# A change to a kernel

A Trainium2 kernel in raw Bass. Each change is traced through the code before it is run; then its result is given, and at the end why.

## The inputs

From the reference program:

~~~python
kernel_name = 'mk_decoder_postln_d1_seqx_r2_31b922'
~~~

The reference program's inputs, by name, type and shape:

~~~text
x: float32 [16, 224, 512]
ctx_2048: float32 [16, 750, 1024]
mask_BxS2_if0: int32 [16, 750]
L0_attn_norm_w: float32 [512]
L0_attn_in_proj_w: float32 [2048, 512]
L0_attn_conv_w: float32 [1024, 4]
L0_attn_conv_b: float32 [1024]
L0_attn_x_proj_w: float32 [64, 1024]
L0_attn_dt_proj_w: float32 [1024, 32]
L0_attn_dt_proj_b: float32 [1024]
L0_attn_A_log: float32 [1024, 16]
L0_attn_Dp: float32 [1024]
L0_attn_out_proj_w: float32 [512, 1024]
L0_xattn_W_in: float32 [512, 512]
L0_xattn_b_in: float32 [512]
L0_xattn_g_res: float32 [512]
L0_xattn_g_init: float32 [1024]
L0_ffn_Wr: float32 [512, 8]
L0_ffn_W1: float32 [8, 512, 2048]
L0_ffn_W2: float32 [8, 2048, 512]
~~~

## The kernel

This version passes the check below. Parts that the changes do not touch are left out, as marked.

~~~python
def build_decoder(nc, t):
    from contextlib import ExitStack
    import concourse.bass as bass
    from concourse import mybir
    fp32, fp32r, i32 = mybir.dt.float32, mybir.dt.float32r, mybir.dt.int32
    ALU, ACT, AX = mybir.AluOpType, mybir.ActivationFunctionType, mybir.AxisListType.X
    NB, L, D = t["x"].shape
    P = 128
    H = L // 2
    DC = D // P
    DI = t["w_out"].shape[0]
    KB = DI // P
    PAIRS = KB // 2
    NS = t["a_log"].shape[1] // KB
    R = t["w_dt"].shape[0] - 1
    DCTX = t["ctx"].shape[2]
    PL = t["patch_lens"].shape[1]
    E, _, F = t["w1"].shape
    CAP = NB * L // E
    CM = CAP // H
    FK = F // P
    GF = 4
    NG = FK // GF
    ROW = D + 4
    QN = 4
# ... lines 26 to 35 left out
    LAST = NB - 1
    EXP_SET, LN_SET, SILU_SET = "natural_log_exp_and_others", "natural_log", "silu_and_others"
    ctx = ExitStack()
    with ctx:
        def sb(name, shape, dt=fp32):
            return ctx.enter_context(nc.sbuf_tensor(name, shape, dt))
        def sem(name):
            return ctx.enter_context(nc.semaphore(name))
# ... lines 44 to 62 left out
        ident, ones = const(P), const(P)
        before = const(H)
# ... lines 65 to 68 left out
        token0, s_iota = const(2 * NB).rearrange("p (b h) -> p b h", b=NB), const(2)
# ... lines 70 to 74 left out
        def part(n):
            at[0] += n
            return small[:, at[0] - n:at[0]]
# ... lines 78 to 80 left out
        norm_w, g_res = part(DC), part(DC)
        g_bc = sb("g_bc", [H, D])
        wr = sb("wr_sb", [P, DC, E])
# ... lines 84 to 92 stand in the diff
        lg = sb("lg", [H, 2, 2, E])
        rt = sb("rt", [H, 4, 2])
        slot_i = sb("slot_i", [H, 2], i32)
# ... lines 96 to 98 left out
        with nc.sbuf_tensor("arena", [P, size[0]], fp32) as arena:
            pass
        DIGITS = -(-PL // H) * NB * (L // 16 + 16)
        with nc.sbuf_tensor("up_to_rows", [P, plan["x_res"][0]], fp32), nc.sbuf_tensor("digits", [P, DIGITS], fp32) as digits:
# ... lines 103 to 112 left out
        gate = flat("gate").rearrange("p (w k l) -> p w k l", w=2, k=KB)
# ... lines 114 to 118 left out
        w_out = flat("w_out").rearrange("p (k d) -> p k d", k=KB)
# ... lines 120 to 124 left out
        hT = flat("hT").rearrange("p (h c l) -> p h c l", h=2, c=DC)
# ... lines 126 to 133 left out
        w1, w1_hi, w1_lo, w2, w2_hi, w2_lo = [[] for _ in range(6)]
        EARLY = 0
        NW = DC * GF * P
        for g in range(NG):
            with nc.sbuf_tensor(f"weights{g}", [P, 2 * NW], fp32) as as_loaded:
# ... lines 139 to 144 left out
        xe_hi, xe_lo = [moe(f"xe_{part}", DC * CAP).rearrange("p (c n) -> p c n", c=DC) for part in ("hi", "lo")]
        HR = 4
        h_hi, h_lo = [moe(f"hidden_{part}", HR * CAP).rearrange("p (f n) -> p f n", f=HR) for part in ("hi", "lo")]
        xrow = [moe(f"xrow{k}", CM * ROW).rearrange("p (m d) -> p m d", m=CM) for k in range(2)]
# ... lines 149 to 151 left out
        r32 = lambda ap: ap.bitcast(fp32r)
# ... lines 153 to 163 left out
        pl_w = arena[0:NB, plan["u"][0]:plan["u"][0] + PL]
        ring = ctx.enter_context(nc.psum_tensor("ring", [P, 2, 1024], fp32))
        yb = [ctx.enter_context(nc.psum_tensor(f"y{i}", [P, 512], fp32)) for i in range(2)]
# ... lines 167 to 172 stand in the diff
        out_rows = t["out"].rearrange("b l d -> (b l) d")
        s_cst, s_small, s_win, s_winz, s_wx, s_wrest, s_pl, s_bidx, s_digit, s_rows, s_prefill = map(sem, (
            "cst_loaded", "small_loaded", "w_in_loaded", "w_in_z_loaded", "w_x_loaded", "rest_loaded", "patch_lens_loaded", "numbers_ready",
            "digit_step", "masks_stored", "slots_prefilled"))
        s_pat, s_plstep, s_mask, s_wxi, s_wz, s_wxa, s_a0, s_aneg = map(sem, (
# ... lines 178 to 180 left out
        w_full = [sem(f"work_full{k}") for k in range(4)]
# ... lines 182 to 187 left out
        decay_ready, u_ready, scan_done, p_ready, pooled_ready, sum_done, y_done, skip_ready, multiplied, y_plain = map(sem, (
# ... lines 189 to 192 left out
        mv_step, n1_step, n2_step, normed, token_set, hx_ready, out0_ready, out0_stored = map(sem, (
            "moments_step", "norm1_step", "norm2_step", "rows_normalised", "token_set", "hx_ready", "out0_ready", "out0_stored"))
        rt_step, ex_ready, scattered = map(sem, ("router_step", "router_exp_ready", "rows_scattered"))
        row_loaded = [sem("row_loaded0"), sem("row_loaded1")]
        w_loaded = [sem(f"weights_loaded{g}") for g in range(NG)]
        w_hi, w1_split, w2_split = map(sem, ("weights_hi", "w1_split", "w2_split"))
        t_full, t_hi, t_split, h_full, hid_hi, hid_split, h_used, o_full, o_copied, b_full, o_free = map(sem, (
# ... lines 200 to 205 stand in the diff
                eng.wait_ge(s, value)
# ... lines 207 to 211 left out
        PE_AT = {"xi0.0": 0, "xi0.1": 0.01, "xi1.0": 0.02, "xi1.1": 1, "xi2.0": 1.01, "xi2.1": 1.02, "tx0": 4, "tx1": 4.01,
# ... lines 213 to 217 left out
        ACT_AT = {"norm2.0": 1, "tap0": 3, "drop0": 3.01, "norm2.1": 4, "tap1": 4.01, "tap2": 4.02, "tx0": 5, "tx1": 5.01,
                  "drop1": 6, "sq0": 7, "tap3": 8, "sq1": 9, "skip1": 9.01, "exp": 11, "silu": 11.01, "hx0": 12, "xp": 14,
                  "skip2": 15, "sp0": 16, "t0": 17, "sp1": 18, "z0": 19, "depool": 21, "z1": 23, "hx1": 23.01, "z2": 24,
                  "t1": 24.01, "sp2": 25, "skip3": 26, "z3": 27, "square": 27.01, "sp3": 28, "logs": 30, "skip0": 31}
        DVE_AT = {"norm21.0": 1, "norm21.1": 1.01, "norm21.2": 2, "conv0.1": 3, "conv0.2": 3.01, "conv0.3": 3.02,
# ... lines 223 to 229 left out
        POOL_AT = {"delta1": 4, "delta2": 4.01, "delta3": 12, "scatter": 24, "ctx": 30, "delta0": 32, "xn": 32.01}
        in_order = lambda names: {name: k for k, name in enumerate(names.split())}
        PE_FIRST = in_order("""xi0.0 xi0.1 xi1.0 xi1.1 xi2.0 xi2.1 xi3.0 xi3.1 counts z0.0 z0.1 xp dt0 dt1 dt2 dt3 ssq z1.0 z1.1 z2.0
                               z2.1 z3.0 z3.1 plain""")
# ... lines 234 to 245 stand in the diff
        AHEAD = {"ssq": 2, "xi0": 1, "xi1": 1, "xi2": 1, "xi3": 1, "xp": 1, "dt0": 1, "dt1": 1, "dt2": 1, "dt3": 1,
                 "z0": 1, "z1": 1, "z2": 1, "z3": 1,
                 "plug": -1, "out0": -1, "out1": -1, "t0": -1, "t1": -1, "xatt0": -1, "xatt1": -1,
                 "tx0": -2, "tx1": -2, "rt": -2, "rank": -2}
        FULL0, FIRST = 2, -2
        bank_of = {n: k for k, names in enumerate(BANKS) for n in names}
# ... lines 252 to 260 stand in the diff
        def job(step, name):
            k = bank_of[name]
            if isinstance(step, int):
                k = next(k for k in range(4) if name in jobs_of[step][k])
                return k, base_of[step][k] + jobs_of[step][k].index(name)
            m = len(BANKS[k])
            return k, step * m + (base_of[FULL0][k] + BANKS[k].index(name) - FULL0 * m)
# ... lines 268 to 305 left out
        def woven(side, main, scan, after=None):
# ... lines 307 to 316 left out
        def together(at, *parts):
            due = [next(part, None) for part in parts]
            while any(due):
                first = min((i for i, name in enumerate(due) if name), key=lambda i: at[due[i]])
                yield at[due[first]]
                due[first] = next(parts[first], None)
# ... lines 323 to 325 left out
        def _(sp):
# ... lines 327 to 397 left out
            def load_rows(e, par):
                sp.dma_start(xrow[par][0:H], xe_dram.rearrange("(e m q) d -> e q m d", q=H, m=CM)[e]
                             ).then_inc(row_loaded[par], 16)
# ... lines 401 to 412 left out
            sp.wait_ge(sum_done, NB * SLOTS)
            sp.wait_ge(out0_stored, NB * 32 - 32)
            for g in range(EARLY):
# ... lines 416 to 422 stand in the diff
            load_expert(1, 1)
# ... lines 424 to 430 left out
        def _(act):
# ... lines 432 to 454 left out
            def routed_rows(e, h):
# ... lines 456 to 459 left out
                nc.scalar.activation(v[:, 3:4], v[:, 2:3], ACT.Exp, scale=-0.5).then_inc(n2_step, 1)
                nc.scalar.activation(v[:, 4:5], v[:, 0:1], ACT.Copy, scale=-1.0).then_inc(n2_step, 1)
                act.wait_ge(n2_step, n + 3)
                nc.scalar.activation(v[:, 5:6], v[:, 4:5], ACT.Copy, scale=v[:, 3:4]).then_inc(n2_step, 1)
                nc.scalar.activation(v[:, 6:7], v[:, 1:2], ACT.Ln, scale=1.0 + 1e-5, bias=eps_sq[0:H]).then_inc(n2_step, 1)
# ... lines 465 to 472 stand in the diff
                v = ln[:, 2 + h]
                act.wait_ge(n2_step, e * 14 + (7 * h + 7))
                nc.scalar.activation(hx[0:H, h], r[0:H, h], ACT.Identity, scale=v[:, 7:8], bias=v[:, 8:9]).then_inc(out0_ready, 1)
                act.wait_ge(out0_ready, e * 2 + (h + 1))
                act.dma_start(out_rows[bass.ds(e * L + h * H, H), :], hx[0:H, h]).then_inc(out0_stored, 16)
# ... lines 478 to 505 left out
            def context_squares(e, j):
                if j == 0:
                    act.wait_ge(ctx_loaded, e * 16 + 16)
                for half in (1, 0):
                    nc.scalar.activation(ctxt[0:H, j, D:2 * D], ctxt[0:H, j, half * D:half * D + D], ACT.Square,
                                         accum_out=cs[:, j, half:half + 1]).then_inc(ctx_step, 1)
                    act.wait_ge(ctx_step, e * 11 + (4 * j + 2 - half))
                nc.scalar.activation(cs[:, j, 2:3], cs[:, j, 0:1], ACT.Identity, bias=cs[:, j, 1:2]).then_inc(ctx_step, 1)
                act.wait_ge(ctx_step, e * 11 + (4 * j + 3))
                nc.scalar.activation(cs[:, j, 3:4], cs[:, j, 2:3], ACT.Ln, scale=1.0 / DCTX, bias=eps[0:H]).then_inc(ctx_step, 1)
# ... lines 516 to 559 left out
            def z_copied(b, par, j):
                if j == 0 and stages(b)[3]:
                    k, n = job(b, "out1")
# ... lines 563 to 568 stand in the diff
                first = isinstance(b, int) and b == -1
                def weights():
                    yield "w_z"
# ... lines 572 to 582 stand in the diff
                        yield f"tx{h}"
                        rows_transposed(b, f"tx{h}", h)
                    yield "exp"
# ... lines 586 to 594 stand in the diff
                        yield f"tap{j}"
                        last_tap(b, par, j)
                def silus():
                    yield "silu"
                    gates(b, par)
                def channels():
# ... lines 601 to 604 left out
                def steps():
# ... lines 606 to 608 left out
                def gate_inputs():
# ... lines 610 to 612 left out
                def residuals():
# ... lines 614 to 616 left out
                def context():
# ... lines 618 to 629 stand in the diff
                    if scan and pro:
                        k, n = job(b, "z3")
                        act.wait_ge(w_full[k], n + 1)
                    nc.scalar.activation(squared(b), xT, ACT.Square).then_inc(sq_ready, 1)
                def skips():
# ... lines 635 to 637 left out
                def first_skip():
                    yield "skip0"
                    skip_columns(nxt, 1 - par, 0)
# ... lines 641 to 650 stand in the diff
                    if s - 2 in POOLED:
# ... lines 652 to 658 left out
                    for i in range(QN):
                        n = k * NS + q * QN + i
                        last = nc.scalar.activation(decays[s % 2][:, i * L:(i + 1) * L], delta[:, k, :], ACT.Exp,
                                                    scale=a_neg[:, n:n + 1])
                    last.then_inc(decay_ready, 1)
                woven(side(b, par), main, stages(b)[2])
# ... lines 665 to 674 stand in the diff
                act.wait_ge(me_step, e * (2 * CM) + (2 * m + 1))
                nc.scalar.activation(mln[:, 3:4], mln[:, 2:3], ACT.Exp, scale=-0.5).then_inc(me_step, 1)
            def copy_results(e):
                for c in (0, 2):
                    act.wait_ge(o_full, e * DC + (c + 1))
                    if c == 0 and (not isinstance(e, int) or e > 0):
                        act.wait_ge(b_full, e * CM)
                    nc.scalar.activation(oT[:, c, :], o_bank[c][:, 0:CAP], ACT.Copy).then_inc(o_copied, 1)
# ... lines 683 to 689 stand in the diff
                if later:
                    copy_results(e - 1)
                for f in range(FK):
# ... lines 693 to 699 left out
                    nc.scalar.activation(r32(h_hi[:, f % HR, :]), h_bank[f % 2][:, 0:CAP], ACT.Relu).then_inc(hid_hi, 1)
                    g = f // GF + 2
                    if f % GF in (1, 2) and not (last and g >= NG):
                        split_weights(e + g // NG, g % NG, f % GF - 1)
                    if later and 2 <= f < 2 + CM:
# ... lines 705 to 712 stand in the diff
            expert(0)
# ... lines 714 to 717 left out
            for m in range(CM):
# ... lines 719 to 724 stand in the diff
                pool.wait_ge(sp_ready, tt * 2 + (j // 2 + 1))
                nc.gpsimd.tensor_tensor(w1p[:, k], w1p[:, k], corr, ALU.subtract).then_inc(dl_step, 1)
# ... lines 727 to 733 left out
            def side(b, par):
                pre, pro, scan, epi, tail = stages(b)
                nxt, e, e2 = b + 1, b - 1, b - 2
# ... lines 737 to 743 left out
                def scatter():
                    yield "scatter"
                    pool.wait_ge(rt_step, e2 * 13 + 13)
                    job_copied(pool, b, "rank")
                    pool.wait_ge(normed, e2 * 2 + 2)
                    pool.wait_ge(token_set, e2 + 1)
                    apart(pool)
# ... lines 751 to 757 stand in the diff
                    pool.wait_ge(ctx_step, e * 11 + 8)
                    if isinstance(b, int) and b == 1:
                        pool.wait_ge(s_wrest, 16 * 6)
                    v = ctxt[0:H, :, 0:D]
                    nc.gpsimd.tensor_tensor(v, v, g_bc[:].unsqueeze(1).to_broadcast([H, 2, D]), ALU.mult).then_inc(ctx_ready, 1)
                def next_rows():
                    yield "xn"
                    pool.wait_ge(rinv_ready, b + 3)
                    if pro:
                        k, n = job(b, "z3")
# ... lines 768 to 774 stand in the diff
                    k, q = s // Q, s % Q
                    need(pool, sum_done, b * SLOTS + s - UB + 1)
                    if isinstance(b, int) and b == 0 and s == 0:
# ... lines 778 to 811 left out
        def _(dve):
# ... lines 813 to 855 left out
            def moments(e, k, h, step_of, name, piece):
                n = e * 8 + 2 * k
                yield f"{piece}.1"
                job_copied(dve, step_of, name)
                nc.vector.bn_stats(st[:], r[0:H, h]).then_inc(mv_step, 1)
                yield f"{piece}.2"
# ... lines 862 to 874 stand in the diff
                    dve.wait_ge(gate_ready, b + 1)
                v = gate[:, par, 2 * j:2 * j + 2, :]
                nc.vector.tensor_tensor(v, v, yb[j % 2][:, 0:2 * L].rearrange("p (k l) -> p k l", k=2), ALU.mult).then_inc(y_done, 1)
# ... lines 878 to 905 left out
            def best_expert(b, e2, n):
# ... lines 907 to 925 left out
                nc.vector.tensor_tensor(lg[:, 0], logits, best, ALU.subtract).then_inc(free, 1)
            def chance(e2, n):
                yield "chance.0"
                dve.wait_ge(ex_ready, e2 + 1)
# ... lines 930 to 937 stand in the diff
                both = lambda i: bank[0:H, i * 2 * E:(i + 1) * 2 * E].rearrange("p (h e) -> p h e", h=2)
                own, place = both(2), bank[0:H, 6 * E:6 * E + 4].rearrange("p (i h) -> p i h", i=2)
                nc.vector.tensor_tensor(own, onehot[:], both(0), ALU.mult).then_inc(rt_step, 1)
                nc.vector.tensor_copy(before_n[:], bank[0:H, 2 * E:3 * E]).then_inc(rt_step, 1)
                yield "slots.1"
                dve.wait_ge(rt_step, n + 9)
                nc.vector.tensor_reduce(place[:, 0], own, AX, ALU.add).then_inc(rt_step, 1)
                yield "slots.2"
                dve.wait_ge(rt_step, n + 11)
                nc.vector.tensor_scalar(place[:, 1], place[:, 0], float(CAP), NO_SLOT, ALU.is_ge, ALU.mult).then_inc(rt_step, 1)
                nc.vector.tensor_tensor(rt[:, 3, :], place[:, 0], rt[:, 1, :], ALU.add).then_inc(rt_step, 1)
                yield "slots.3"
                dve.wait_ge(rt_step, n + 13)
                nc.vector.tensor_tensor(slot_i[:], place[:, 1], rt[:, 3, :], ALU.add).then_inc(free, 1)
            def patches(b, e):
                bank, free = job_full(dve, b, "plug")
                dve.wait_ge(g_exp, e + 1)
                for c in range(2):
# ... lines 956 to 961 stand in the diff
                n = e2 * 13
                first = isinstance(b, int) and b == -1
                def last_gate():
                    yield "gate3"
                    gated(e, 1 - par, PAIRS - 1)
                def gates():
                    for j in range(PAIRS - 1):
                        yield f"gate{j}"
# ... lines 970 to 975 stand in the diff
                def routing():
                    yield from best_expert(b, e2, n)
                    yield from chance(e2, n)
                    yield from slots_of(b, n)
                def residuals():
# ... lines 981 to 990 left out
                def context_weights():
                    yield "w_xa"
                    dve.wait_ge(s_wrest, 16 * 6)
                    for c in range(DC):
                        nc.vector.tensor_scalar(w_xa[:, c, :], w_xa[:, c, :], g_res[:, c:c + 1], None, ALU.mult).then_inc(s_wxa, 1)
# ... lines 996 to 1003 stand in the diff
                    q = s % Q
# ... lines 1005 to 1021 left out
                woven(side(b, par), main, stages(b)[2], product)
# ... lines 1023 to 1043 stand in the diff
                    dve.wait_ge(o_full, e * DC + (c + 1))
                    if c == 1 and (not isinstance(e, int) or e > 0):
                        dve.wait_ge(b_full, e * CM)
                    nc.vector.tensor_copy(oT[:, c, :], o_bank[c][:, 0:CAP]).then_inc(o_copied, 1)
# ... lines 1048 to 1063 left out
            def expert(e, par, last=False):
# ... lines 1065 to 1067 left out
                for f in range(FK):
# ... lines 1069 to 1078 left out
                    if f % GF in (2, 3) and not (last and g >= NG):
# ... lines 1080 to 1087 stand in the diff
            expert(0, 0)
# ... lines 1089 to 1099 left out
        @block.tensor
# ... lines 1101 to 1108 stand in the diff
                bank, full = start_job(step, name)
                for c in range(DC):
                    last = nc.tensor.transpose(bank[:, c * H:(c + 1) * H], src[:, c * P:(c + 1) * P], ident[0:H, 0:H])
                last.then_inc(full, 1)
# ... lines 1113 to 1129 left out
            def dt_project(step, j):
                bank, full = start_job(step, f"dt{j}")
                job_copied(pe, step, "xp")
                for i in range(2):
# ... lines 1134 to 1152 stand in the diff
                if isinstance(b, int) and b == 1:
                    pe.wait_ge(s_wxa, DC)
                bank, full = start_job(b, f"xatt{h}")
# ... lines 1156 to 1164 left out
                for c in range(h + 1):
                    rows = H + (c == 0)
                    last = nc.tensor.matmul(o, decay[0:rows, c, h * H:(h + 1) * H], ctxt[0:rows, c, 0:D], start=False, stop=(c == h))
                last.then_inc(full, 1)
            def patches_to_here(b, e):
                bank, full = start_job(b, "plug")
                if e == 0:
                    pe.wait_ge(s_mask, 16)
                for c in range(2):
# ... lines 1174 to 1187 stand in the diff
                cols = bank[0:H, 0:3 * E].rearrange("p (i e) -> p i e", i=3)
                nc.tensor.matmul(cols, ident[0:H, 0:H], before_n[:].unsqueeze(1).to_broadcast([H, 3, E]), start=True, stop=False)
# ... lines 1190 to 1192 left out
            def channels(b, nxt, par):
                bank, full = start_job(b, "xp")
# ... lines 1195 to 1200 left out
                last.then_inc(full, 1)
            def squares(b):
                bank, full = start_job(b, "ssq")
                pe.wait_ge(sq_ready, b + 3)
# ... lines 1205 to 1210 stand in the diff
                def inputs():
                    for j in range(PAIRS):
                        yield from in_project(b, f"xi{j}", j, 0)
                def gate_inputs():
# ... lines 1215 to 1231 left out
                def steps():
                    yield "xp"
                    channels(b, nxt, par)
                    for j in range(PAIRS):
# ... lines 1236 to 1252 stand in the diff
                def context():
# ... lines 1254 to 1257 left out
                    for h in range(2):
                        yield from cross(b, h)
# ... lines 1260 to 1267 stand in the diff
                    k, q = s // Q, s % Q
# ... lines 1269 to 1318 left out
            def rows_back(e, m):
                if m == 0:
                    pe.wait_ge(o_copied, e * DC + DC)
                if m >= 2:
                    pe.wait_ge(o_free, e * CM + (m - 1))
                for c in range(DC):
# ... lines 1325 to 1337 stand in the diff
                for m in range(CM):
# ... lines 1339 to 1359 left out
def kernel(**inputs):
# ... lines 1361 to 1365 left out
    NB, L, D = g["x"].shape
    P, H, E, R = 128, L // 2, g["L0_ffn_Wr"].shape[1], g["L0_attn_dt_proj_w"].shape[1]
# ... lines 1368 to 1372 left out
    rows = np.arange(H)
# ... lines 1374 to 1411 left out
~~~

## The check

Each version is built for the chip and then run in the instruction-level simulator with its race detector on. The run must end, and the outputs must be finite and agree with the reference within bounds. A version can fail by a data race, a semaphore race, a deadlock, NaN or inf, wrong values, a read of memory that it has not written, or a refusal by the build. The simulator fills memory that was never written with NaN and refuses most reads of bytes that still belong to an earlier tile.

## Change 1, to the kernel above

~~~diff
--- before.py
+++ after.py
@@ -84,9 +84,11 @@
         rinv = sb("rinv", [P, 2, L])
         dbl = sb("dbl", [3 * R, L])
         x2e = sb("x2e", [H, 2, ROW])
+        x2e_last = sb("x2e_last", [H, 2, ROW])
         decay = sb("decay", [H + 1, 2, L])
         mask = sb("mask", [H, 2, NB])
         st = sb("st", [H, 6])
+        routed = lambda e2: x2e_last if e2 == LAST else x2e
         ln = sb("ln", [H, 4, 9])
         cs = sb("cs", [H, 2, 5])
         onehot = sb("onehot", [H, 2, E])
@@ -167,6 +169,7 @@
         wb = [ctx.enter_context(nc.psum_tensor(f"work{i}", [P, 512], fp32)) for i in range(2)]
         o_bank = [ring[:, 0, 0:512], ring[:, 0, 512:1024], ring[:, 1, 0:512], ring[:, 1, 512:1024]]
         job_bank, h_bank, t_bank = wb + yb, wb, yb
+        turned_in = lambda e, m: (t_bank + h_bank)[m] if isinstance(e, int) and e == 0 else t_bank[m % 2]
         bc_dram = dram("bc_rows", (2, 2 * NS, L))
         mask_dram = dram("mask_rows", (L, NB))
         xe_dram = dram("expert_rows", (E * CAP, ROW))
@@ -200,6 +203,8 @@
             "xeT_full", "xeT_hi", "xeT_split", "hidden_full", "hidden_hi", "hidden_split", "hidden_used", "o_full", "o_copied", "rows_back", "o_free"))
         mm_step, me_step, ids_ready = map(sem, ("moe_moments_step", "moe_rstd_step", "ids_ready"))
         out_scattered = [sem("out_scattered0"), sem("out_scattered1")]
+        last_clear = sem("last_rows_cleared")
+        first_rows = [sem(f"first_rows{m}") for m in range(CM)]
         wait_kept = sem("wait_kept")
         def need(eng, s, value):
             if not isinstance(value, int) or value > 0:
@@ -234,12 +239,25 @@
         ACT_FIRST = in_order("""w_z tap0 tap1 tap2 tap3 silu z0 square xp sp0 sp1 sp2 sp3 z1 logs skip0 z2 z3""")
         DVE_FIRST = in_order("""conv0.1 conv0.2 conv0.3 conv1.1 conv1.2 conv1.3 conv2.1 conv2.2 conv2.3 conv3.1
                                 conv3.2 conv3.3 counted corr0 corr1 corr2 corr3""")
-        PE_DRAIN = in_order("""out0.0 out0.1 tx0 plug out0.2 out0.3 out1.0 out1.1 out1.2 out1.3 tx1 rt t0 rank t1 xatt0.0 xatt0.1
-                               xatt0.2 xatt1.0 xatt1.1 xatt1.2""")
-        ACT_DRAIN = in_order("""norm2.0 drop0 tx0 norm2.1 drop1 sq0 sq1 depool tx1 hx0 t0 hx1 t1 exp""")
-        DVE_DRAIN = in_order("""norm21.0 gate3 norm21.1 norm21.2 res0.0 patches res0.1 res0.2 res1.0 res1.1 res1.2 best.0
-                                best.1 best.2 best.3 best.4 chance.0 chance.1 slots.0 slots.1 slots.2 slots.3 norm20.0 norm20.1
-                                norm20.2""")
+        PE_LAST = {"tx0": 4, "tx1": 4.01, "rt": 4.02, "out0.0": 6, "out0.1": 7, "out0.2": 7.01, "out0.3": 7.02, "out1.0": 7.03,
+                   "out1.1": 7.04, "out1.2": 9, "out1.3": 9.01, "t0": 11.5, "rank": 12.2, "t1": 14, "plug": 14.5, "xatt0.0": 17,
+                   "xatt0.1": 17.5, "xatt0.2": 18.5, "xatt1.0": 18.6, "xatt1.1": 19, "xatt1.2": 20, "last0.0": 24, "last1.0": 25,
+                   "last0.1": 26, "last1.1": 27, "last0.2": 29, "last1.2": 30, "next0": 30.01}
+        ACT_LAST = {"norm2.0": 1, "drop0": 3, "norm2.1": 4, "tx0": 5, "tx1": 5.01, "drop1": 6, "sq0": 7, "sq1": 9, "skip1": 9.01,
+                    "hx0": 10.5, "exp": 11, "silu": 11.01, "t0": 12, "hx1": 13, "t1": 14.5, "skip2": 15, "depool": 15.5,
+                    "next2.0": 22, "drop_next0": 23, "next2.1": 24, "drop_next1": 25, "skip3": 26, "sq_next0": 28, "sq_next1": 29}
+        DVE_LAST = {"norm21.0": 1, "norm21.1": 1.01, "norm21.2": 2, "gate3": 5, "best.0": 6, "best.1": 6.01, "best.2": 7, "best.3": 7.01, "best.4": 7.02, "res0.0": 9, "res0.1": 9.01,
+                    "res0.2": 9.02, "res1.0": 11, "res1.1": 11.01, "res1.2": 11.02, "chance.0": 12, "chance.1": 12.01, "gate0": 13,
+                    "slots.0": 13.01, "slots.1": 13.02, "slots.2": 14, "slots.3": 14.01, "patches": 17, "norm20.0": 20,
+                    "norm20.1": 20.01, "norm20.2": 20.02, "last1.0": 22, "last1.1": 22.01, "last1.2": 22.02, "gate1": 24, "gate2": 29}
+        POOL_LAST = {"delta1": 4, "delta2": 4.01, "ctx": 11, "delta3": 12, "scatter": 16}
+        PE_DRAIN = in_order("""plug out0.3 tx0 tx1 out1.3 rt t0 xatt0.0 rank t1 xatt0.1 xatt0.2 xatt1.0 xatt1.1 xatt1.2""")
+        ACT_DRAIN = in_order("""tx0 depool tx1 hx0 t0 hx1 exp t1 w1_hi""")
+        ACT_END = in_order("""norm2.0 drop0 w2_hi tx0 norm2.1 tx1 exp drop1""")
+        DVE_DRAIN = in_order("""gate3 patches res0.0 res0.1 res0.2 res1.0 res1.1 res1.2 best.0 best.1 best.2 best.3 best.4
+                                chance.0 chance.1 slots.0 slots.1 slots.2 slots.3 norm20.0 norm20.1 norm20.2 w1_lo""")
+        DVE_END = in_order("""norm21.0 norm21.1 norm21.2 w2_lo best.0 best.1 best.2 best.3 best.4 chance.0 chance.1
+                              slots.0 slots.1 slots.2 slots.3""")
         POOL_DRAIN = in_order("""ctx scatter""")
         FIRST_PART = lambda at, job: at[job if job in at else job + ".0"]
         BANKS = tuple(tuple(sorted((j for j in JOB_BANK if JOB_BANK[j] == k), key=lambda j: FIRST_PART(PE_AT, j))) for k in range(4))
@@ -252,9 +270,9 @@
         jobs_of = {s: [[n for n in names if 0 <= s + AHEAD[n] < NB] for names in BANKS] for s in range(FIRST, NB + 2)}
         first_jobs = sorted(sum(jobs_of[-1], []), key=lambda j: FIRST_PART(PE_FIRST, j))
         jobs_of[-1] = [first_jobs[k::4] for k in range(4)]
-        for s in (NB, NB + 1):
-            last_jobs = sorted(sum(jobs_of[s], []), key=lambda j: FIRST_PART(PE_DRAIN, j))
-            jobs_of[s] = [last_jobs[k::4] for k in range(4)]
+        jobs_of[LAST] = [sorted(names, key=lambda j: FIRST_PART(PE_LAST, j)) for names in jobs_of[LAST]]
+        jobs_of[NB] = [["out0", "t0", "xatt0"], ["out1", "t1", "xatt1"], ["tx0", "plug", "rt"], ["tx1", "rank"]]
+        jobs_of[NB + 1] = [["rt"], ["rank"], ["tx1"], ["tx0"]]
         base_of = {FIRST: [0] * len(BANKS)}
         for s in range(FIRST, NB + 2):
             base_of[s + 1] = [n + len(names) for n, names in zip(base_of[s], jobs_of[s])]
@@ -416,7 +434,8 @@
                 load_weights(0, g)
             sp.wait_ge(scattered, NB * 32)
             sp.wait_ge(out0_stored, NB * 32)
-            load_rows(0, 0)
+            for m in range(CM):
+                sp.dma_start(xrow[0][0:H, m], xe_dram[m * H:(m + 1) * H]).then_inc(first_rows[m], 16)
             for g in range(EARLY, NG):
                 load_weights(0, g)
             load_rows(1, 1)
@@ -465,8 +484,11 @@
                 act.wait_ge(n2_step, n + 5)
                 nc.scalar.activation(v[:, 7:8], v[:, 6:7], ACT.Exp, scale=-0.5).then_inc(n2_step, 1)
                 if h == 0:
-                    need(act, scattered, e * 32)
-                nc.scalar.activation(x2e[:, h, 0:D], r[0:H, h], ACT.Identity, scale=v[:, 3:4], bias=v[:, 5:6]).then_inc(normed, 1)
+                    if e == LAST:
+                        act.wait_ge(last_clear, 1)
+                    else:
+                        need(act, scattered, e * 32)
+                nc.scalar.activation(routed(e)[:, h, 0:D], r[0:H, h], ACT.Identity, scale=v[:, 3:4], bias=v[:, 5:6]).then_inc(normed, 1)
                 act.wait_ge(n2_step, n + 6)
                 nc.scalar.activation(v[:, 8:9], v[:, 4:5], ACT.Copy, scale=v[:, 7:8]).then_inc(n2_step, 1)
             def dropped_rows(e, h):
@@ -563,6 +585,10 @@
                     act.wait_ge(w_full[k], n + 1)
                 bank, free = job_full(act, b, f"z{j}")
                 nc.scalar.activation(gate[:, 1 - par, 2 * j:2 * j + 2, :], bank[:, 0:2 * L], ACT.Copy).then_inc(free, 1)
+            def split_weights(e, g, k):
+                if k == 0:
+                    act.wait_ge(w_loaded[g], e * 32 + 32)
+                nc.scalar.activation(r32((w1_hi, w2_hi)[k][g]), (w1, w2)[k][g], ACT.Copy).then_inc(w_hi, 1)
             def side(b, par):
                 pre, pro, scan, epi, tail = stages(b)
                 nxt, e, e2 = b + 1, b - 1, b - 2
@@ -572,11 +598,11 @@
                     act.wait_ge(s_winz, 16 * DC)
                     for c in range(DC):
                         nc.scalar.activation(w_in[:, c, DI:2 * DI], w_in[:, c, DI:2 * DI], ACT.Copy, scale=norm_w[:, c:c + 1]).then_inc(s_wz, 1)
-                def rows():
+                def rows(name, e2):
                     for h in range(2):
-                        yield f"norm2.{h}"
+                        yield f"{name}{h}"
                         routed_rows(e2, h)
-                    nc.scalar.activation(x2e[:, :, D + 1], token0[0:H, bass.ds(e2, 1), :].rearrange("p o h -> p (o h)"), ACT.Copy
+                    nc.scalar.activation(routed(e2)[:, :, D + 1], token0[0:H, bass.ds(e2, 1), :].rearrange("p o h -> p (o h)"), ACT.Copy
                                          ).then_inc(token_set, 1)
                 def routing():
                     for h in range(2):
@@ -586,9 +612,9 @@
                     job_copied(act, b, "rt")
                     apart(act)
                     nc.scalar.activation(lg[:, 1], lg[:, 0], ACT.Exp).then_inc(ex_ready, 1)
-                def dropped():
+                def dropped(name, e2):
                     for h in range(2):
-                        yield f"drop{h}"
+                        yield f"{name}{h}"
                         dropped_rows(e2, h)
                 def taps():
                     for j in range(PAIRS):
@@ -618,12 +644,16 @@
                     for h in range(2):
                         yield f"t{h}"
                         rows_transposed(b, f"t{h}", h)
+                def context_rows(name, e):
+                    for j in range(2):
+                        yield f"{name}{j}"
+                        context_squares(e, j)
                 def depool():
-                    for j in range(2):
-                        yield f"sq{j}"
-                        context_squares(e, j)
                     yield "depool"
                     depool_weights(b, e)
+                def expert_weights():
+                    yield ("w1_hi", "w2_hi")[b - NB]
+                    split_weights(0, 0, b - NB)
                 def next_rows():
                     yield "square"
                     act.wait_ge(xT_loaded, (b + 2) * 16 + 16)
@@ -641,10 +671,13 @@
                 def logarithms():
                     yield "logs"
                     logs(b)
-                return together(ACT_FIRST if first else ACT_DRAIN if not scan and not pre else ACT_AT, *(part() for part, there in (
-                    (rows, tail), (routing, tail), (dropped, tail), (taps, pro), (silus, pro or scan), (channels, pro), (steps, pro),
-                    (gate_inputs, pro), (residuals, epi), (context, epi), (depool, epi), (next_rows, pre), (logarithms, pre or pro),
-                    (weights, first), (skips, scan), (first_skip, pro)) if there))
+                return together(ACT_FIRST if first else ACT_LAST if b == LAST else ACT_DRAIN if b == NB else ACT_END if b == NB + 1 else ACT_AT, *(part() for part, there in (
+                    (lambda: rows("norm2.", e2), tail and b != NB), (lambda: rows("next2.", e), b == LAST), (routing, tail),
+                    (lambda: dropped("drop", e2), tail and b != NB), (lambda: dropped("drop_next", e), b == LAST),
+                    (taps, pro), (silus, pro or scan), (channels, pro), (steps, pro), (gate_inputs, pro), (residuals, epi),
+                    (context, epi), (lambda: context_rows("sq", e), epi and b != NB), (lambda: context_rows("sq_next", b), b == LAST),
+                    (depool, epi), (next_rows, pre), (logarithms, pre or pro), (weights, first), (skips, scan), (first_skip, pro),
+                    (expert_weights, b >= NB)) if there))
             def body(b, par):
                 def main(s):
                     k, q = s // Q, s % Q
@@ -665,10 +698,6 @@
                 if isinstance(b, int) and b == 1:
                     act.wait_ge(s_prefill, 16)
             run_steps(act, body)
-            def split_weights(e, g, k):
-                if k == 0:
-                    act.wait_ge(w_loaded[g], e * 32 + 32)
-                nc.scalar.activation(r32((w1_hi, w2_hi)[k][g]), (w1, w2)[k][g], ACT.Copy).then_inc(w_hi, 1)
             def norm3(e, m):
                 act.wait_ge(mm_step, e * (3 * CM) + (3 * m + 2))
                 nc.scalar.activation(mln[:, 2:3], mln[:, 1:2], ACT.Ln, bias=eps[0:H]).then_inc(me_step, 1)
@@ -683,7 +712,7 @@
             def take_rows(e):
                 for m in range(CM):
                     act.wait_ge(t_full, e * CM + (m + 1))
-                    nc.scalar.activation(r32(xe_hi[:, :, m * H:(m + 1) * H]), t_bank[m % 2][:, 0:DC * H].rearrange("p (c n) -> p c n", c=DC),
+                    nc.scalar.activation(r32(xe_hi[:, :, m * H:(m + 1) * H]), turned_in(e, m)[:, 0:DC * H].rearrange("p (c n) -> p c n", c=DC),
                                          ACT.Copy).then_inc(t_hi, 1)
             def expert(e, last=False):
                 later = not isinstance(e, int) or e > 0
@@ -705,8 +734,6 @@
                         norm3(e - 1, f - 2)
                 if not last:
                     take_rows(e + 1)
-            for k in range(2):
-                split_weights(0, 0, k)
             take_rows(0)
             for k in range(2):
                 split_weights(0, 1, k)
@@ -719,6 +746,7 @@
                 norm3(E - 1, m)
         @block.gpsimd
         def _(pool):
+            nc.gpsimd.memset(x2e_last[:], 0.0).then_inc(last_clear, 1)
             def make_delta(tt, j, par):
                 n, k = tt * 12 + 3 * j, slice(2 * j, 2 * j + 2)
                 relu, corr = (delta[:, k], dx[:, k]) if j < PAIRS - 1 else (sp3[:, 0], sp3[:, 1])
@@ -751,7 +779,7 @@
                     for h in range(2):
                         nc.gpsimd.indirect_dma_start(
                             out=xe_dram, out_offset=bass.IndirectOffsetOnAxis(ap=slot_i[:, h:h + 1], axis=0),
-                            in_=x2e[:, h, :], in_offset=None, bounds_check=E * CAP - 1, oob_is_err=False,
+                            in_=routed(e2)[:, h, :], in_offset=None, bounds_check=E * CAP - 1, oob_is_err=False,
                         ).then_inc(scattered, 16)
                 def context():
                     yield "ctx"
@@ -768,7 +796,7 @@
                         pool.wait_ge(w_full[k], n + 1)
                         apart(pool)
                     nc.gpsimd.tensor_tensor(xn, xT, rinv[:, 1:2, :].to_broadcast([P, DC, L]), ALU.mult).then_inc(xn_ready, 1)
-                return together(POOL_DRAIN if not scan and not pre else POOL_AT, *(part() for part, there in (
+                return together(POOL_LAST if b == LAST else POOL_DRAIN if not scan and not pre else POOL_AT, *(part() for part, there in (
                     (late_steps, scan), (first_steps, pro), (scatter, tail), (context, epi), (next_rows, pre)) if there))
             def body(b, par):
                 def main(s):
@@ -862,13 +890,13 @@
                 dve.wait_ge(mv_step, n + 1)
                 apart(dve)
                 nc.vector.bn_aggr(ln[:, k, 0:2], st[:]).then_inc(mv_step, 1)
-            def layer_norm2(step_of, e, h):
-                yield f"norm2{h}.0"
+            def layer_norm2(step_of, e, h, piece="norm2"):
+                yield f"{piece}{h}.0"
                 bank, free = job_full(dve, step_of, f"xatt{h}")
                 dve.wait_ge(n1_step, e * 12 + (6 * h + 6))
                 dve.wait_ge(hx_ready, e * 2 + (1 + h))
                 nc.vector.scalar_tensor_tensor(r[0:H, h], r[0:H, h], ln[:, h, 7:8], bank[0:H, 0:D], ALU.mult, ALU.add).then_inc(free, 1)
-                yield from moments(e, 2 + h, h, step_of, f"xatt{h}", f"norm2{h}")
+                yield from moments(e, 2 + h, h, step_of, f"xatt{h}", f"{piece}{h}")
             def gated(b, par, j):
                 dve.wait_ge(sum_done, b * SLOTS + 2 * Q * (j + 1))
                 if j == 0:
@@ -930,8 +958,9 @@
                 nc.vector.tensor_reduce(rt[:, 2, :], lg[:, 1], AX, ALU.add).then_inc(rt_step, 1)
                 yield "chance.1"
                 dve.wait_ge(rt_step, n + 7)
-                need(dve, scattered, e2 * 32)
-                nc.vector.reciprocal(x2e[:, :, D], rt[:, 2, :]).then_inc(rt_step, 1)
+                if e2 < LAST:
+                    need(dve, scattered, e2 * 32)
+                nc.vector.reciprocal(routed(e2)[:, :, D], rt[:, 2, :]).then_inc(rt_step, 1)
             def slots_of(b, n):
                 yield "slots.0"
                 bank, free = job_full(dve, b, "rank")
@@ -956,6 +985,10 @@
                     last = nc.vector.scalar_tensor_tensor(decay[0:H, c], bank[0:H, 0:L], s_from[0:H, c:c + 1], decay[0:H, c],
                                                           ALU.is_ge, ALU.mult)
                 last.then_inc(free, 1)
+            def split_weights(e, g, k):
+                w, hi, lo, ready = ((w1[g], w1_hi[g], w1_lo[g], w1_split), (w2[g], w2_hi[g], w2_lo[g], w2_split))[k]
+                dve.wait_ge(w_hi, e * (2 * NG) + (2 * g + k + 1))
+                nc.vector.tensor_tensor(r32(lo), w, hi, ALU.subtract).then_inc(ready, 1)
             def side(b, par):
                 pre, pro, scan, epi, tail = stages(b)
                 e, e2 = b - 1, b - 2
@@ -970,6 +1003,11 @@
                         gated(b, par, j)
                 def rows():
                     yield from layer_norm2(b - 1, e2, 1)
+                def last_rows():
+                    yield from layer_norm2(b, e, 1, "last")
+                def expert_weights():
+                    yield ("w1_lo", "w2_lo")[b - NB]
+                    split_weights(0, 0, b - NB)
                 def convolutions():
                     for j in range(PAIRS):
                         yield from conv(b, par, j)
@@ -996,8 +1034,8 @@
                 def patched():
                     yield "patches"
                     patches(b, e)
-                return together(DVE_FIRST if first else DVE_DRAIN if not scan and not pre else DVE_AT, *(part() for part, there in (
-                    (last_gate, epi), (gates, scan), (rows, tail), (convolutions, pro), (routing, tail), (residuals, epi),
+                return together(DVE_FIRST if first else DVE_LAST if b == LAST else DVE_DRAIN if b == NB else DVE_END if b == NB + 1 else DVE_AT, *(part() for part, there in (
+                    (last_gate, epi), (gates, scan), (rows, tail and b != NB), (last_rows, b == LAST), (expert_weights, b >= NB), (convolutions, pro), (routing, tail), (residuals, epi),
                     (corrections, pro), (patched, epi), (all_masks, first), (context_weights, isinstance(b, int) and b == 0)) if there))
             def body(b, par):
                 def main(s):
@@ -1023,21 +1061,21 @@
                 if isinstance(b, int) and b == 1:
                     dve.wait_ge(s_prefill, 16)
             run_steps(dve, body)
-            def split_weights(e, g, k):
-                w, hi, lo, ready = ((w1[g], w1_hi[g], w1_lo[g], w1_split), (w2[g], w2_hi[g], w2_lo[g], w2_split))[k]
-                dve.wait_ge(w_hi, e * (2 * NG) + (2 * g + k + 1))
-                nc.vector.tensor_tensor(r32(lo), w, hi, ALU.subtract).then_inc(ready, 1)
             def take_rows(e, par):
                 if not isinstance(e, int) or e >= 2:
                     for k in range(2):
                         dve.wait_ge(out_scattered[k], e * (8 * CM) - 8 * CM)
                     apart(dve)
-                dve.wait_ge(row_loaded[par], (e - par) * 8 + 16)
+                if isinstance(e, int) and e == 0:
+                    for m in range(CM):
+                        dve.wait_ge(first_rows[m], 16)
+                else:
+                    dve.wait_ge(row_loaded[par], (e - par) * 8 + 16 * par)
                 nc.vector.tensor_copy(ids[:, par, :], xrow[par][0:H, :, D + 1]).then_inc(ids_ready, 1)
                 for m in range(CM):
                     dve.wait_ge(t_hi, e * CM + (m + 1))
                     cols = slice(m * H, (m + 1) * H)
-                    nc.vector.tensor_tensor(r32(xe_lo[:, :, cols]), t_bank[m % 2][:, 0:DC * H].rearrange("p (c n) -> p c n", c=DC),
+                    nc.vector.tensor_tensor(r32(xe_lo[:, :, cols]), turned_in(e, m)[:, 0:DC * H].rearrange("p (c n) -> p c n", c=DC),
                                             xe_hi[:, :, cols], ALU.subtract).then_inc(t_split, 1)
             def copy_results(e):
                 for c in (1, 3):
@@ -1080,8 +1118,6 @@
                         split_weights(e + g // NG, g % NG, f % GF - 2)
                 if not last:
                     take_rows(e + 1, 1 - par)
-            for k in range(2):
-                split_weights(0, 0, k)
             take_rows(0, 0)
             for k in range(2):
                 split_weights(0, 1, k)
@@ -1101,8 +1137,8 @@
         def _(pe):
             def start_job(step, name):
                 k, n = job(step, name)
-                if isinstance(step, int) and step == NB and k >= 2 and name == jobs_of[NB][k][0]:
-                    pe.wait_ge(y_done, NB * PAIRS)
+                if step == NB and k >= 2 and name == jobs_of[NB][k][0]:
+                    pe.wait_ge(y_done, NB * PAIRS - (k == 2))
                 need(pe, w_free[k], n)
                 return job_bank[k], w_full[k]
             def transposes(step, name, src):
@@ -1134,19 +1170,24 @@
                     o = (2 * j + i) * P
                     last = nc.tensor.matmul(bank[:, i * L:(i + 1) * L], w_dt[0:R + 1, o:o + P], dbl[0:R + 1, :], start=True, stop=True)
                 last.then_inc(full, 1)
-            def out_project(b, par, h):
-                yield f"out{h}.0"
-                if isinstance(b, int) and b == 1 and h == 0:
-                    pe.wait_ge(s_wrest, 16 * 6)
-                bank, full = start_job(b, f"out{h}")
-                for k in range(KB):
-                    if k == 0 or k == KB - 2:
-                        pe.wait_ge(y_done, b * PAIRS - (k == 0))
-                    last = nc.tensor.matmul(bank[0:H, 0:D], gate[:, 1 - par, k, h * H:(h + 1) * H], w_out[:, k, :],
-                                            start=(k == 0), stop=(k == KB - 1))
-                    if k % 2 and k < KB - 1:
-                        yield f"out{h}.{k // 2 + 1}"
-                last.then_inc(full, 1)
+            def out_project(step, par, h, pairs, name="out"):
+                for j in pairs:
+                    yield f"{name}{h}.{j}"
+                    if step == 1 and h == 0 and j == 0:
+                        pe.wait_ge(s_wrest, 16 * 6)
+                    if j == 0:
+                        start_job(step, f"out{h}")
+                    k, n = job(step, f"out{h}")
+                    bank, full = job_bank[k], w_full[k]
+                    if step == NB:
+                        pe.wait_ge(y_done, step * PAIRS - (PAIRS - 1 - j))
+                    elif j == 0 or j == PAIRS - 1:
+                        pe.wait_ge(y_done, step * PAIRS - (j == 0))
+                    for k in (2 * j, 2 * j + 1):
+                        last = nc.tensor.matmul(bank[0:H, 0:D], gate[:, 1 - par, k, h * H:(h + 1) * H], w_out[:, k, :],
+                                                start=(k == 0), stop=(k == KB - 1))
+                    if j == PAIRS - 1:
+                        last.then_inc(full, 1)
             def cross(b, h):
                 e = b - 1
                 yield f"xatt{h}.0"
@@ -1174,14 +1215,17 @@
                     last = nc.tensor.matmul(bank[0:H, 0:L], mask[:, c, e:e + 1].to_broadcast([H, H]), upto[0:H, c, :],
                                             start=(c == 0), stop=(c == 1))
                 last.then_inc(full, 1)
-            def logits(b):
-                bank, full = start_job(b, "rt")
-                for h in range(2):
+            def logits(b, halves):
+                if 0 in halves:
+                    start_job(b, "rt")
+                k, n = job(b, "rt")
+                for h in halves:
                     job_copied(pe, b, f"tx{h}")
                     for c in range(DC):
-                        last = nc.tensor.matmul(bank[0:H, h * E:(h + 1) * E], hT[:, h, c, :], wr[:, c, :],
+                        last = nc.tensor.matmul(job_bank[k][0:H, h * E:(h + 1) * E], hT[:, h, c, :], wr[:, c, :],
                                                 start=(c == 0), stop=(c == DC - 1))
-                last.then_inc(full, 1)
+                if 1 in halves:
+                    last.then_inc(w_full[k], 1)
             def ranks(b, e2):
                 bank, full = start_job(b, "rank")
                 pe.wait_ge(rt_step, e2 * 13 + 5)
@@ -1205,6 +1249,9 @@
                 for c in range(DC):
                     last = nc.tensor.matmul(bank[:, 0:L], ones, squared(b)[:, c, :], start=(c == 0), stop=(c == DC - 1))
                 last.then_inc(full, 1)
+            def rows_turned(step, e2, h):
+                pe.wait_ge(normed, e2 * 2 + (h + 1))
+                transposes(step, f"tx{h}", routed(e2)[:, h])
             def side(b, par):
                 pre, pro, scan, epi, tail = stages(b)
                 nxt, e, e2 = b + 1, b - 1, b - 2
@@ -1236,17 +1283,25 @@
                         yield f"dt{j}"
                         dt_project(b, j)
                 def routing():
-                    for h in range(2):
+                    for h in range(b == NB, 2):
                         yield f"tx{h}"
-                        pe.wait_ge(normed, e2 * 2 + (h + 1))
-                        transposes(b, f"tx{h}", x2e[:, h])
+                        rows_turned(b, e2, h)
+                        if e2 == LAST and h == 0:
+                            yield f"tx{h}"
+                            logits(b, (0,))
                     yield "rt"
-                    logits(b)
+                    logits(b, (1,) if e2 == LAST else (0, 1))
                     yield "rank"
                     ranks(b, e2)
+                def next_routing():
+                    yield "next0"
+                    rows_turned(NB, e, 0)
                 def outputs():
                     for h in range(2):
-                        yield from out_project(b, par, h)
+                        yield from out_project(b, par, h, range(PAIRS))
+                def last_outputs():
+                    for h in range(2):
+                        yield from out_project(b, par, h, (PAIRS - 1,))
                 def patches():
                     yield "plug"
                     patches_to_here(b, e)
@@ -1260,8 +1315,10 @@
                 def next_rows():
                     yield "ssq"
                     squares(b)
-                return together(PE_FIRST if pro and not scan else PE_DRAIN if not scan and not pre else PE_AT, *(part() for part, there in (
-                    (inputs, pro), (gate_inputs, pro), (steps, pro), (routing, tail), (outputs, epi), (patches, epi),
+                return together(PE_FIRST if pro and not scan else PE_LAST if b == LAST else PE_DRAIN if not scan and not pre else PE_AT, *(part() for part, there in (
+                    (inputs, pro), (gate_inputs, pro), (steps, pro), (routing, tail), (outputs, epi and b != NB), (last_outputs, b == NB),
+                    (lambda: out_project(NB, 1 - par, 0, range(PAIRS - 1), "last"), b == LAST),
+                    (lambda: out_project(NB, 1 - par, 1, range(PAIRS - 1), "last"), b == LAST), (next_routing, b == LAST), (patches, epi),
                     (context, epi), (next_rows, pre), (tokens, isinstance(b, int) and b == -1), (plain, isinstance(b, int) and b == -1)) if there))
             def body(b, par):
                 def main(s):
@@ -1325,13 +1382,16 @@
                     last = nc.tensor.transpose(t_bank[m % 2][0:H, c * P:(c + 1) * P], oT[:, c, m * H:(m + 1) * H], ident)
                 last.then_inc(b_full, 1)
             def take_row(e, par, m):
-                pe.wait_ge(row_loaded[par], (e - par) * 8 + 16)
-                if m >= 2:
+                if isinstance(e, int) and e == 0:
+                    pe.wait_ge(first_rows[m], 16)
+                else:
+                    pe.wait_ge(row_loaded[par], (e - par) * 8 + 16 * par)
+                if m >= 2 and (not isinstance(e, int) or e >= 1):
                     pe.wait_ge(t_split, e * CM + (m - 1))
                 elif not isinstance(e, int) or e >= 2:
                     pe.wait_ge(o_free, e * CM + (m + 3 - 2 * CM))
                 for c in range(DC):
-                    last = nc.tensor.transpose(t_bank[m % 2][:, c * H:(c + 1) * H], xrow[par][0:H, m, c * P:(c + 1) * P], ident[0:H, 0:H])
+                    last = nc.tensor.transpose(turned_in(e, m)[:, c * H:(c + 1) * H], xrow[par][0:H, m, c * P:(c + 1) * P], ident[0:H, 0:H])
                 last.then_inc(t_full, 1)
             def expert(e, par):
                 later = not isinstance(e, int) or e > 0
~~~

### Trace

1. The diff, hunk by hunk.
- Buffers: `x2e_last` [H,2,ROW] and `routed(e2)` are added.
- PSUM: `turned_in` gives expert 0 the list `t_bank + h_bank`, which is y0, y1, work0, work1.
- Semaphores: `last_clear` and `first_rows[m]` are added.
- Order tables: `PE_LAST`, `ACT_LAST`, `DVE_LAST`, `POOL_LAST` and new drain and end tables; `jobs_of[LAST]`, `[NB]` and `[NB+1]` are rewritten.
- SP: one DMA per m for expert 0's rows.
- ACT: `routed_rows` target and wait; `split_weights(0,0,k)` moves into steps NB and NB+1; `next2`, `drop_next` and `sq_next` are pulled into step LAST.
- Pool: a memset of `x2e_last`; the scatter source follows `routed`.
- DVE: `last` norm pieces, `reciprocal` target, moved split, new waits in `take_rows`.
- PE: `start_job` wait, `out_project` by pairs, `logits` by halves, `next0`, `take_row` waits.

2. Which tile does each tail piece serve? At b = LAST, e = LAST-1 and e2 = LAST-2. `norm2.` serves LAST-2 and `next2.` serves LAST-1. At b = NB, e2 = LAST-1 and `rows` is off (`tail and b != NB`), matching the early run. At NB+1, e2 = LAST and `rows` runs. Each tile is normalised once. `drop` and `drop_next` pair the same way, and so do `sq` and `sq_next`: `sq_next` takes e = b = LAST, so NB needs none.

3. Can `next2.0` overwrite `x2e` under tile LAST-2's scatter? It keeps `need(act, scattered, e * 32)` with e = LAST-1, so both scatters of tiles 0..LAST-2 are complete. That scatter is at Pool 16, fed by `slots.3` at DVE 14.01; ACT reaches `next2.0` at 22. It is ordered, and no cycle appears.

4. Who writes `x2e_last` first? Pool's memset covers all ROW columns, then `last_clear` rises to 1. ACT waits `act.wait_ge(last_clear, 1)` before its h = 0 write. DVE's `reciprocal` into column D has no direct wait, but it follows `ex_ready`, which follows rt, tx0, `normed` and so `last_clear`. The token column follows on ACT. The scatter waits `normed`, `token_set` and `job_copied(pool, b, "rank")`. Columns D+2 and D+3 hold zeros. Every byte has a writer.

5. Are comparisons such as `e2 == LAST`, `e2 < LAST` and `range(b == NB, 2)` safe if b is a register expression? Other code guards with `isinstance`. `run_steps` is left out, so whether any step is dynamic is not visible. Steps LAST, NB and NB+1 have different stages from the steady ones and must be integers; the rest stays a risk.

6. Early output projection. `out_project(NB, 1 - par, 0, range(PAIRS - 1), "last")` reads `gate[:, 1 - (1 - par)]`, which is `gate[:, par]`, the half that `gated(b, par, j)` writes at LAST. The tables give gate0..gate3, so PAIRS = 4. Pair j waits `y_done` ≥ 4*NB - (3 - j): 4NB-3, 4NB-2, 4NB-1. Gate j of tile LAST brings it to 4(NB-1)+j+1, which is the same. At NB, j = 3 waits 4NB. `start_job` occurs only at j = 0, and the full increment only at j = 3. The two open groups sit in banks 0 and 1 (`jobs_of[NB]`), so neither start flag clears the other's bits.

7. Do these jobs start behind every LAST job of their bank? `last0.0` is at 24; the last job start at LAST is `xatt1.0` at 18.6. xatt0 is freed by `norm20.0` at DVE 20 and xatt1 by `last1.0` at 22. `need(pe, w_free[k], n)` can be met.

8. `next0` starts tx0 of NB in bank 2, which is yb[0]. The wait is `NB * PAIRS - (k == 2)` = 4NB-1, so gate2, the last reader of yb[0] (j % 2 == 0), is done. Bank 3's tx1 waits 4NB, so gate3 is done. No collision follows.

9. Walk of step NB. PE plug needs tx0 freed; ACT's first piece is tx0. `out0.3` and tx1 need gate3, DVE's first piece. rt is third in bank 2 and needs plug freed by `patches`, which needs `g_exp` from depool, ACT's second piece. t0 needs out0 freed by res0 and hx0, which ACT does after tx1. `xatt0.0` needs bank 0 freed of t0, which ACT copies before hx1. rank needs best, after res1 and PE's earlier `out1.3`. ACT exp follows best.4, and its t1 follows PE's t1 after rank. The printed edges close without a cycle; inside `cross` the later waits are left out.

10. Walk of NB+1. PE does tx0, half 0 of the logits after `job_copied(pe, b, "tx0")`, then tx1. ACT does norm2.0, drop0, w2_hi, tx0, norm2.1. Half 1 opens with start=True in the same bank, yet half 0's group has already ended; by the Trainium skill's page on PSUM, that flag clears bits, not data. rt, rank, tx1 and tx0 have separate banks.

11. Moved weight split: does `act.wait_ge(w_loaded[g], e * 32 + 32)` in step NB wait on something later? If group 0 were loaded after `sp.wait_ge(scattered, NB * 32)`, ACT would block its own tail. The early loop, `for g in range(EARLY)`, follows only `sum_done` NB*SLOTS and `out0_stored` NB*32-32, both met by step LAST's work. `EARLY = 0` stands before a loop whose body is left out, so its final value is unseen. A zero would leave that early loop empty, but that cannot be concluded from the printed lines. Given EARLY ≥ 1, w1_hi at NB and w2_hi at NB+1 proceed. DVE waits `w_hi` 1 and 2, in the order ACT raises them. Whether the hi and lo areas overlap live data is likewise unseen.

12. Context for LAST: `sq_next0` waits `ctx_loaded` for tile LAST. The load on SP is left out. ACT has done depool of LAST-1 at 15.5, and PE ends xatt1 at 20, before 28, so a load behind those can complete. `ctx_step` runs 11 per tile and depool of LAST-1 precedes, so the counts hold.

13. Expert 0's rows. `xe_dram[m * H:(m + 1) * H]` equals the old pattern's m slice for e = 0. `row_loaded[0]` now starts at expert 2: (2-0)*8+0 = 16. Parity 1: e = 1 gives 16, e = 3 gives 32. All agree with the loads. Each `first_rows[m]` has one DMA and a wait for 16.

14. PE's transposes into work0 and work1 at m = 2, 3 have no free wait. They wait `first_rows[m]`, whose DMAs SP issues after `scattered` NB*32; that follows rank's copy and the whole rt chain, so those banks are read out. m = 0, 1 follow the tx copies likewise. Four targets suit CM ≤ 4. ACT and DVE read the same `turned_in`, with DVE behind `t_hi`, so their reads do not meet.

15. Is h_bank rewritten by expert 0's first hidden matmul while DVE still reads m = 2 or 3? The PE's wait on `t_split` is in left-out lines; the matmul consumes `xe_lo`, so such a wait must exist, though its place is unseen. For e = 1, m ≥ 2 keeps `t_split`; for m < 2, y0 and y1 were split before expert 0's products.

16. Weighing: the printed waits balance, and no certain fault appears. The riskiest new access is the pair of transposes into work0 and work1, closed by `pe.wait_ge(first_rows[m], 16)` behind `sp.wait_ge(scattered, NB * 32)`. What remains is a hang through the early weight split or context load, or a race on unseen overlays. The forecast is a pass.

Verdict before the run: it passes the check (chance of passing: 71 in 100).

### Result

The version failed with a data race.

~~~text
RaceCondition: Single-core race (core 0)
WRITE(slot_i) without proper synchronization with prior op READ(slot_i) that updates rows_scattered to 464, but this WRITE only waited on rows_scattered >= 448.
Prior Instruction I-9332 :  PL DMACopy out=[dt.float32@expert_rows_set:[[516, 3584], [1, 516]]] in=[dt.float32@x2e_set:[[1032, 112], [1, 516]], dt.int32@slot_i_set:[[2, 112], [1, 1]], R[Pool_val_3583_9330]] queue=qPoolDynamic mode=Copy oob_is_err=False cce_op=AluOpType.bypass single_packet=False ant_dge_precooked=False  update:S[rows_scattered]+=16
Current Instruction I-14039 : DVE TensorTensor wait:S[router_step]>=208 out=[dt.int32@slot_i_set:[[2, 112], [1, 2]]] in=[dt.float32@work1_set+50:[[512, 112], [1, 2]], dt.float32@rt_set+6:[[8, 112], [1, 2]]] op=AluOpType.add  update:S[work_free1]++1
  Fil
~~~

## Trying a fix

The write waits for `router_step` 208. In `slots.3` that is `n + 13` with `n = e2 * 13`, so `e2` is 15. The prior read is the scatter's `h = 0` DMA of tile 14, which raises `rows_scattered` to 14*32+16 = 464. DVE had only waited for 448, tile 14's own `e2 * 32`. The old `need(dve, scattered, e2 * 32)` in `chance.1` demanded 480 for tile 15 and protected `slot_i` as well as `x2e`. Change 1 put it under `if e2 < LAST`, since `x2e_last` is separate, but `slot_i` is still shared. The repair can supply 480 before the last `slot_i` write. Placed at `slots.3`, it leaves the last `reciprocal` free of the wait. `x2e` and the other printed scatter operands need nothing. The message is cut after `Fil`.

~~~diff
--- before.py
+++ after.py
@@ -977,4 +977,6 @@
                 nc.vector.tensor_tensor(rt[:, 3, :], place[:, 0], rt[:, 1, :], ALU.add).then_inc(rt_step, 1)
                 yield "slots.3"
+                if n == LAST * 13:
+                    dve.wait_ge(scattered, LAST * 32)
                 dve.wait_ge(rt_step, n + 13)
                 nc.vector.tensor_tensor(slot_i[:], place[:, 1], rt[:, 3, :], ALU.add).then_inc(free, 1)
~~~

The wait for 480 covers both scatters of tile 14, which read `slot_i`. Pool issues them in step NB and needs nothing from NB+1, so no cycle arises. Tile 15's scatters follow the rank job's copy, hence this wait, so their increments cannot race with it. Earlier tiles keep their wait in `chance.1`. The remaining risk is a hidden fault in the expert phase, such as `work0` reused before `t_split`; a pass is more likely. Chance of passing: 85 in 100.

The patched version passed the check.

The patched version passed, so the run bears out the missing wait. No chip ran it. The patch cures the fault for tile 15 and keeps `x2e_last` and the early pieces. It gives up only the overlap of the last `slot_i` write with tile 14's scatters. A second index buffer for LAST, read by the scatter through a choice like `routed`, could have kept that overlap; it was not run.

## Why change 1 failed

The rule that decides the case is the Trainium skill's, on DMA: completion is known only at the full semaphore count. `slot_i = sb("slot_i", [H, 2], i32)` is one buffer for all tiles, and Pool's scatter reads it as the offsets of an indirect DMA. Before the change, the wait in `chance.1` guarded DVE's writes of `slot_i` and `x2e`, and ACT's `need(act, scattered, e * 32)` in `routed_rows`, which change 1 also drops for tile 15, asked for the same count. No printed wait orders the pair in the failing version, so a chip could scatter rows by wrong slots; how often was not measured.

The trace in hindsight. No step visited `slot_i`. Of the hunk in `chance.1`, step 1 records only "`reciprocal` target" and passes over the wait that became conditional there. Step 4 came nearest: it saw that the `reciprocal` "has no direct wait" and asked only whether `x2e_last` had been cleared and written. Step 3 asked about a scatter still in flight, but only for `x2e` and tile LAST-2. The silent assumption was that the `scattered` wait protected the row buffer alone.

Printed code showed otherwise. The scatter takes `ap=slot_i[:, h:h + 1]` beside `in_=routed(e2)[:, h, :]`, and `slots.3` writes `slot_i[:]` right behind `dve.wait_ge(rt_step, n + 13)`, a semaphore that Pool's scatter does not raise. The other waits printed in `slots_of` do not name `scattered` either.

Step 15 also rested on "such a wait must exist", which is no evidence, although the patched version passed. Step 16's "the printed waits balance" was false for this pair, and its list of what remained allowed a race only "on unseen overlays", while this one lay in printed lines.

To carry over. When a second buffer lets a wait be skipped, list every operand of the instruction that the wait covered, an indirect DMA's offsets included, and check that the reads of each single-buffered one are still ordered, by a wait of their own or through other waits, before its next write.
